# A change to a kernel

A Trainium2 kernel in raw Bass. Each change is traced through the code before it is run; then its result is given, and at the end why.

## The inputs

From the reference program:

~~~python
kernel_name = 'mk_conv_seq_d4_conv_nchw512_r2_ba6bea'
~~~

The reference program's inputs, by name, type and shape:

~~~text
x: float32 [8, 256, 32, 32]
L0_conv_gn_w: float32 [256]
L0_conv_gn_b: float32 [256]
L0_conv_qkv_w: float32 [768, 256]
L0_conv_qkv_b: float32 [768]
L0_conv_proj_w: float32 [256, 256]
L0_conv_proj_b: float32 [256]
L1_conv_pre_g: float32 [256]
L1_conv_pre_b: float32 [256]
L1_conv_norm_g: float32 [256]
L1_conv_norm_b: float32 [256]
L1_conv_post_g: float32 [256]
L1_conv_post_b: float32 [256]
L1_conv_pos_emb: float32 [1, 256, 32, 32]
L1_conv_wq: float32 [256, 256]
L1_conv_wk: float32 [256, 256]
L1_conv_wv: float32 [256, 256]
L1_conv_wq0: float32 [128, 256]
L1_conv_wq1: float32 [128, 256]
L1_conv_wk0: float32 [128, 256]
L1_conv_wk1: float32 [128, 256]
L1_conv_wv0: float32 [128, 256]
L1_conv_wv1: float32 [128, 256]
L1_conv_sa_w1: float32 [32, 256, 1, 1]
L1_conv_sa_b1: float32 [32]
L1_conv_sa_w2: float32 [32, 32, 3, 3]
L1_conv_sa_b2: float32 [32]
L1_conv_sa_w3: float32 [1, 32, 1, 1]
L1_conv_sa_b3: float32 [1]
L1_conv_ff_w1: float32 [256, 512]
L1_conv_ff_b1: float32 [256]
L1_conv_ff_w2: float32 [256, 256]
L1_conv_ff_b2: float32 [256]
L1_conv_out_w: float32 [256, 256]
L1_conv_out_b: float32 [256]
L2_conv_gn_w: float32 [256]
L2_conv_gn_b: float32 [256]
L2_conv_qkv_w: float32 [768, 256]
L2_conv_qkv_b: float32 [768]
L2_conv_proj_w: float32 [256, 256]
L2_conv_proj_b: float32 [256]
L3_conv_gn_w: float32 [256]
L3_conv_gn_b: float32 [256]
L3_conv_qkv_w: float32 [768, 256]
L3_conv_qkv_b: float32 [768]
L3_conv_out_w: float32 [256, 256]
L3_conv_out_b: float32 [256]
~~~

## The kernel

This version passes the check below. Parts that the changes do not touch are left out, as marked.

~~~python
from contextlib import ExitStack
import numpy as np
import concourse.bass as bass
from concourse import mybir
F32 = mybir.dt.float32
F32R = mybir.dt.float32r
ALU = mybir.AluOpType
ACT = mybir.ActivationFunctionType
AX = mybir.AxisListType
P = 128
SAMPLES = 8
C = 256
CT = C // P
SIDE = 32
T = SIDE * SIDE
HALF = 512
NH = T // HALF
KT = T // P
D = 32
GROUP = 4
QT = HALF // P
PACK = []
# ... lines 23 to 33 left out
AT = {}
# ... lines 35 to 38 left out
COLS = _c
class Attention:
    def __init__(self, name, wide, units, ctiles, scale, biased, lead, spread):
        self.name, self.wide, self.units, self.ctiles = name, wide, units, ctiles
        self.scale, self.biased = scale, biased
        self.lead, self.spread = lead, spread
        self.items = 4 if wide else KT
        self.tiles = 1 if wide else 2
        self.slots = self.items // 2 if wide else self.items
        self.maxima = 4 * NH if wide else GROUP * QT * NH
        self.steps = [(u, qh) for u in range(units) for qh in range(NH)] if wide else \
                     [(g, qh) for qh in range(NH) for g in range(units)]
        assert sum(lead) == sum(spread) == self.maxima
NARROW_LEAD, NARROW_SPREAD = [0, 0, 6, 6, 6, 14], [5, 5, 5, 5, 5, 5, 2, 0]
PAIRS = 3
P_RING = 3
HEAD_SCALE = 1.0 / float(np.sqrt(D))
ATT0 = Attention("0", False, 2, 1, HEAD_SCALE, True, NARROW_LEAD, NARROW_SPREAD)
ATT1 = Attention("1", False, 2, 1, HEAD_SCALE, False, NARROW_LEAD, NARROW_SPREAD)
ATTM = Attention("m", True, 2, 1, 1.0 / float(np.sqrt(P)), False, [0, 0, 2, 2, 2, 2], [0, 4, 4, 0])
ATT2 = Attention("2", False, 2, 1, HEAD_SCALE, True, NARROW_LEAD, NARROW_SPREAD)
ATT3 = Attention("3", True, 1, 2, 1.0 / float(np.sqrt(C)), True, [0, 0, 0, 0, 4, 4], [0, 4, 4, 0])
LAYERS = (ATT0, ATT1, ATTM, ATT2, ATT3)
NORMS = 6
N_STEPS = sum(len(a.steps) for a in LAYERS)
N_TILES = sum(6 + len(a.steps) * a.items * a.tiles for a in LAYERS) + 3 * NH + 4 + 3 * NH
N_MX = sum(len(a.steps) * (a.maxima + 1 + a.wide) for a in LAYERS) + 2 * NORMS
N_SLOTS = sum(len(a.steps) * a.slots for a in LAYERS)
assert N_TILES % 2 == 0 and N_MX % 2 == 0 and N_SLOTS % P_RING == 0
PER = {
    "tile_full": N_TILES, "tile_read0": N_TILES // 2, "tile_read1": N_TILES // 2,
    "mx_full": N_MX, "mx_read": N_MX,
    "p_used": N_SLOTS, "p_summed": sum(len(a.steps) * a.slots for a in LAYERS if a.wide),
    "pair_ready": PAIRS * sum(len(a.steps) for a in LAYERS if not a.wide),
    "pair_used": PAIRS * sum(len(a.steps) for a in LAYERS if not a.wide), "border": 1,
    "acc_ready": sum(len(a.steps) for a in LAYERS if a.wide),
    "av_read": N_STEPS, "av_normed": N_STEPS, "nm_ready": N_STEPS, "row_ready": 16 * N_STEPS,
    "hi_ready": 4 * len(LAYERS),
# ... lines 77 to 81 left out
class Count:
    def __init__(self, b):
        self.b, self.n = b, {}
    def next(self, name, k=1):
        self.n[name] = self.n.get(name, 0) + k
        return self.at(name, self.n[name])
    def at(self, name, n):
        return self.b * PER[name] + n
    def tile(self):
        self.n["tile"] = self.n.get("tile", -1) + 1
        return self.n["tile"]
    def tile_free(self, n):
        return self.at("tile_read0", n // 2)
    def tile_read(self, n):
        return self.at("tile_read0", n // 2 + 1)
    def tile_full(self, n):
        return self.at("tile_full", n + 1)
    def mx(self, k=1):
        self.n["mx"] = self.n.get("mx", -1) + k
        return self.n["mx"]
def build_program(nc, x, pos, pack, out, vec_per_sample):
    PER["vec"] = vec_per_sample
    ctx = ExitStack()
    with ctx:
        def sb(name, shape, dt=F32):
            return ctx.enter_context(nc.sbuf_tensor(name, shape, dt))
        W = sb("weights", [P, COLS])
        ONES = sb("ones", [P, P])
        ONEROW = sb("one_row", [1, P], F32R)
        POWER = sb("power", [P, 2])
        BOUT = sb("folded_bias", [P, 3, CT])
        X = sb("x_res", [P, CT, T])
        A = sb("act_a", [P, CT, T])
        H = sb("act_h", [P, CT, T])
        E = sb("act_e", [P, CT, T])
        AO = sb("att_out", [P, CT, T])
        Q0 = sb("q_hi0", [P, T], F32R)
        K0 = sb("k_hi0", [P, T], F32R)
        VT = sb("v_tokens", [P, KT, C])
        QS = sb("q_stack", [P, NH, 2 * GROUP, HALF], F32R)
        KS = sb("k_stack", [P, 2 * GROUP, T], F32R)
        PR = sb("probs", [P, P_RING, 4, HALF])
        PAIR = sb("probs_pair", [P, 4, HALF])
        NOTE = sb("note", [P, 2])
        PAUSE = sb("pause", [P, 1])
        MC = sb("max_cols", [P, GROUP * QT, NH])
        NM = sb("neg_max", [P, GROUP * QT])
        NT_ = sb("neg_max_t", [GROUP * QT, P], F32R)
        AVS = sb("av_copy", [P, 2, HALF])
        RC = sb("recip", [P, HALF])
        ST = sb("stats", [P, CT, NH, 6])
        MV = sb("mean_var", [P, CT, 2])
        GM = sb("group_mean", [P, CT])
        DV = sb("deviation", [P, CT])
        SQ = sb("dev_squared", [P, CT])
        VV = sb("var_plus", [P, CT])
        VS = sb("group_var", [P, CT])
        VE = sb("var_eps", [P, CT])
        RS = sb("rstd", [P, CT])
        GA = sb("gn_scale", [P, CT])
        GB = sb("gn_shift", [P, CT])
        GT = sb("gn_shift_neg", [P, CT])
        WT = [ctx.enter_context(nc.psum_tensor(f"work{i}", [P, 2, HALF], F32)) for i in range(2)]
        AVP = ctx.enter_context(nc.psum_tensor("av", [P, HALF], F32))
        AV2 = ctx.enter_context(nc.psum_tensor("av2_or_sums", [P, HALF], F32))
        MX = [ctx.enter_context(nc.psum_tensor(f"mx{i}", [P, HALF], F32)) for i in range(2)]
        ACC = PAIR[:, 0, :]
        EDGE = SIDE + 2
        S1 = PAIR[0:3 * D, :, :].rearrange("p a b -> p (a b)")[:, 0:EDGE * EDGE].rearrange("p (r c) -> p r c", c=EDGE)
        PRF = PR[:, :, :, :].rearrange("p a b c -> p (a b c)")
        QSF = QS[:, :, :, :].rearrange("p a h n -> p (a h n)")
        S2 = PRF[0:D, 0:T]
        NR = KS[0:1, 0, :].rearrange("o (a n) -> o a n", a=2)
        NARROW_PARTS = {("q", "hi", 0): Q0[:, :], ("k", "hi", 0): K0[:, :]}
# ... lines 156 to 158 left out
        WIDE_PARTS = {(o, part, g): QSF[:, (4 * i + 2 * j + g) * T:(4 * i + 2 * j + g + 1) * T]
                      for i, part in enumerate(("hi", "lo")) for j, o in enumerate("qk") for g in range(2)}
        S = {n: ctx.enter_context(nc.semaphore(n)) for n in PER}
        consts = ctx.enter_context(nc.semaphore("consts"))
        folded_mm = ctx.enter_context(nc.semaphore("folded_mm"))
        folded = ctx.enter_context(nc.semaphore("folded"))
        CONSTS = 5
        def w(name, parts=P):
            a, n = AT[name]
            return W[0:parts, a:a + n]
        def wcol(name, i, parts=P, base=0):
            a, _ = AT[name]
            return W[base:base + parts, a + i:a + i + 1]
        def read(slot):
            return S[f"tile_read{slot}"]
        block = ctx.enter_context(nc.Block())
        @block.sync
        def _(sp):
# ... lines 177 to 179 left out
            with sp.Fori(0, SAMPLES) as b:
                c = Count(b)
                def stacks(att):
                    tiles = [c.tile() for _ in range(6)]
# ... lines 184 to 198 left out
                def rows(att):
                    for u, qh in att.steps:
                        n = c.mx(att.maxima + 1)
                        sp.wait_ge(S["mx_read"], c.at("mx_read", n + 1))
                        sp.dma_start(QS[96:97, qh, GROUP * u:GROUP * u + GROUP, :]
                                     .rearrange("o h (a n) -> o (h a) n", n=P).bitcast(F32),
                                     NT_[:, :].bitcast(F32)).then_inc(S["row_ready"], 16)
                        for _ in range(att.items * att.tiles):
                            c.tile()
                def wide_rows(att):
                    steps = len(att.steps)
                    for s in range(steps):
                        if s >= 2:
                            c.mx(1)
                        n = c.mx(att.maxima + 1)
                        sp.wait_ge(S["mx_read"], c.at("mx_read", n + 1))
                        sp.dma_start(NR[0:1, s % 2, :].rearrange("o (a n) -> o a n", n=P).bitcast(F32),
                                     NT_[0:QT, :].bitcast(F32)).then_inc(S["row_ready"], 16)
                        for _ in range(att.items * att.tiles):
                            c.tile()
                    c.mx(min(2, steps))
# ... lines 220 to 222 left out
                for _ in range(NH + 4):
                    c.tile()
# ... lines 225 to 229 left out
                for _ in range(3 * NH):
                    n = c.tile()
                sp.wait_ge(read(n % 2), c.tile_read(n))
                sp.dma_start(H[:, :, :], x[(b + 1) % SAMPLES].rearrange("(t p) n -> p t n", p=P))\
                  .then_inc(S["x_loaded"], 16)
# ... lines 235 to 238 left out
                for _ in range(NH):
                    c.tile()
# ... lines 241 to 243 left out
                for _ in range(NH):
                    n = c.tile()
                    sp.wait_ge(read(n % 2), c.tile_read(n))
                sp.dma_start(out[b].rearrange("(t p) n -> p t n", p=P), X[:, :, :]).then_inc(S["x_res_free"], 16)
            sp.wait_ge(S["x_res_free"], 16 * (SAMPLES + 1))
# ... lines 249 to 251 left out
        def _(pool):
# ... lines 253 to 258 left out
            with pool.Fori(0, SAMPLES) as b:
                c = Count(b)
                def rstd():
                    pool.wait_ge(S["gn_var"], c.next("gn_var"))
                    pool.tensor_tensor(RS[:, :], VE[:, :], POWER[:, :], ALU.pow).then_inc(S["gn_rstd"], 1)
                def pairs(att):
                    for _ in range(6):
                        c.tile()
                    for _ in att.steps:
                        for i in range(att.items):
                            made = [c.tile() for _ in range(att.tiles)]
                            m = slot[0]
                            slot[0] += 1
                            if i % 2 == 1 and i < 2 * PAIRS:
                                for n in made:
                                    pool.wait_ge(read(n % 2), c.tile_read(n))
                                if pair[0]:
                                    pool.wait_ge(S["pair_used"], c.at("pair_used", pair[0]))
                                pair[0] += 1
                                pool.tensor_tensor(PAIR[:, :, :].rearrange("p a b -> p (a b)"),
                                                   PR[:, (m - 1) % P_RING, :, :].rearrange("p a b -> p (a b)"),
                                                   PR[:, m % P_RING, :, :].rearrange("p a b -> p (a b)"), ALU.add)\
                                    .then_inc(S["pair_ready"], 1)
                def skip(att):
                    for _ in range(6 + len(att.steps) * att.items * att.tiles):
                        c.tile()
                    slot[0] += len(att.steps) * att.slots
                slot, pair = [0], [0]
                rstd()
                pairs(ATT0)
                pool.wait_ge(S["p_used"], c.at("p_used", slot[0]))
                pool.memset(S1, 0.0).then_inc(S["border"], 1)
                rstd()
                rstd()
                for _ in range(NH + 4):
                    c.tile()
                pairs(ATT1)
                skip(ATTM)
                for _ in range(3 * NH):
                    c.tile()
# ... lines 299 to 303 left out
        def _(act):
            act.wait_ge(S["x_res_free"], 16)
            act.wait_ge(consts, CONSTS)
            with act.Fori(0, SAMPLES) as b:
# ... lines 308 to 311 left out
                def qkv(att):
                    for i in range(6):
                        n = c.tile()
                        act.wait_ge(S["tile_full"], c.tile_full(n))
                        src = WT[n % 2][:, :, :].rearrange("p a b -> p (a b)")
                        if i < 4:
                            g, o = i // 2, "qk"[i % 2]
                            dst = (WIDE_PARTS if att.wide else NARROW_PARTS)[o, "hi", g]
                            if att.biased:
                                ins = act.activation(dst, src, ACT.Identity, bias=wcol(f"b{o}{att.name}", g))
                            else:
                                ins = act.activation(dst, src, ACT.Identity)
                            ins.then_inc(S["hi_ready"], 1)
                        else:
                            k = 4 * (i - 4)
                            act.activation(VT[:, k:k + 4, :].rearrange("p a b -> p (a b)"), src, ACT.Identity)\
                               .then_inc(read(n % 2), 1)
                def evacuate(att):
                    act.wait_ge(S["p_used"], c.at("p_used", slot_end[0]))
                    if steps[0]:
                        act.wait_ge(S["av_normed"], c.at("av_normed", steps[0]))
                    second = AV2 if (not att.wide or att.ctiles == 2) else None
                    if second is None:
                        act.activation(AVS[:, 0, :], AVP[:, :], ACT.Identity).then_inc(S["av_read"], 1)
                    else:
                        act.activation(AVS[:, 0, :], AVP[:, :], ACT.Identity)
                        act.activation(AVS[:, 1, :], second[:, :], ACT.Identity).then_inc(S["av_read"], 1)
                    steps[0] += 1
                slot_end = [0]
                def attention(att):
                    first_slot, first_sum = slot[0], summed[0]
                    for s in range(len(att.steps)):
                        for i in range(att.items):
                            for t in range(att.tiles):
                                half = i % 2 if att.wide else t
                                if half == 0 and slot[0] >= P_RING:
                                    act.wait_ge(S["p_used"], c.at("p_used", slot[0] - P_RING + 1))
                                    if att.wide and slot[0] - first_slot >= P_RING:
                                        act.wait_ge(S["p_summed"], c.at("p_summed", summed[0] - P_RING + 1))
                                if half == 0 and not att.wide:
                                    if s == 0 and i == 1:
                                        act.wait_ge(S["stack_ready1"], c.next("stack_ready1", 16 * 24))
                                    if i in (3, 5, 7):
                                        act.wait_ge(S["pair_ready"], c.next("pair_ready"))
                                n = c.tile()
                                act.wait_ge(S["tile_full"], c.tile_full(n))
                                act.activation(PR[:, slot[0] % P_RING, 2 * half:2 * half + 2, :], WT[n % 2][:, :, :],
                                               ACT.Exp, scale=att.scale).then_inc(read(n % 2), 1)
                                if half == 1:
                                    slot[0] += 1
                                    if att.wide:
                                        summed[0] += 1
                            if i == 0 and s > 0:
                                evacuate(att)
                        slot_end[0] = slot[0]
                    evacuate(att)
                for att in LAYERS:
                    qkv(att)
                    attention(att)
                    if att in (ATT0, ATT2, ATT3):
                        for _ in range(NH):
                            c.tile()
                    if att is ATT0:
                        act.wait_ge(S["border"], c.next("border"))
                        n = c.tile()
                        act.wait_ge(S["tile_full"], c.tile_full(n))
                        for j in range(3):
                            ins = act.activation(
                                S1[D * j:D * j + D, 1:SIDE + 1, 2 - j:2 - j + SIDE],
                                WT[n % 2][D * j:D * j + D, :, :].rearrange("p a (r c) -> p (a r) c", c=SIDE),
                                ACT.Silu, bias=wcol("bsa1", 0, D, D * j))
                        ins.then_inc(read(n % 2), 1)
                        n = c.tile()
                        act.wait_ge(S["tile_full"], c.tile_full(n))
                        act.activation(S2[:, :], WT[n % 2][0:D, :, :].rearrange("p a b -> p (a b)"), ACT.Silu,
                                       bias=wcol("bsa2", 0, D)).then_inc(read(n % 2), 1)
                        for nh in range(NH):
                            n = c.tile()
# ... lines 390 to 392 left out
                    if att is ATTM:
                        for dst, bias, func in ((H, "bff1", ACT.Silu), (E, "bff2", ACT.Identity),
                                                (A, "bffo", ACT.Identity)):
                            for nh in range(NH):
                                n = c.tile()
# ... lines 398 to 403 left out
        def _(dve):
# ... lines 405 to 411 left out
            with dve.Fori(0, SAMPLES) as b:
                c = Count(b)
                def chain(ins):
                    ins.then_inc(S["vec"], 1)
                    dve.wait_ge(S["vec"], c.next("vec"))
# ... lines 417 to 444 left out
                def apply_to(src, dst):
                    def apply(t, scale, shift):
                        dve.tensor_scalar(dst[:, t, :], src[:, t, :], scale, shift, ALU.mult, ALU.add)\
                           .then_inc(S["act_ready"], 1)
                        c.next("act_ready")
                    return apply
                def maxima(att, k):
                    for _ in range(k):
                        n = c.mx()
                        i = mi[0]
                        mi[0] += 1
                        dve.wait_ge(S["mx_full"], c.at("mx_full", n + 1))
                        if att.wide:
                            col, kh = i // NH, i % NH
                        else:
                            qt, kh, j = i // (NH * GROUP), i // GROUP % NH, i % GROUP
                            col = j * QT + qt
                        dve.tensor_reduce(MC[:, col, kh:kh + 1], MX[n % 2][:, :], AX.X, ALU.max)\
                           .then_inc(S["mx_read"], 1)
                    if mi[0] == att.maxima and k:
                        cols = QT if att.wide else GROUP * QT
                        dve.wait_ge(S["mx_read"], c.at("mx_read", n + 1))
                        dve.tensor_reduce(NM[:, 0:cols], MC[:, 0:cols, :], AX.X, ALU.max, negate=True)\
                           .then_inc(S["nm_ready"], 1)
                        c.next("nm_ready")
                mi = [0]
                def columns(att):
                    cols = QT if att.wide else GROUP * QT
                    n = c.mx()
                    if c.n.get("row_ready"):
                        dve.wait_ge(S["row_ready"], c.at("row_ready", c.n["row_ready"]))
                    dve.wait_ge(S["mx_full"], c.at("mx_full", n + 1))
                    dve.tensor_copy(NT_[0:cols, :], MX[n % 2][0:cols, 0:P]).then_inc(S["mx_read"], 1)
                    c.next("row_ready", 16)
                    mi[0] = 0
                def qkv(att):
                    parts = WIDE_PARTS if att.wide else NARROW_PARTS
                    for i in range(6):
                        n = c.tile()
                        if i < 4:
                            g, o = i // 2, "qk"[i % 2]
                            dve.wait_ge(S["hi_ready"], c.next("hi_ready"))
                            dve.scalar_tensor_tensor(
                                out=parts[o, "lo", g], in0=WT[n % 2][:, :, :].rearrange("p a b -> p (a b)"),
                                scalar=wcol(f"b{o}{att.name}", g) if att.biased else 0.0,
                                in1=parts[o, "hi", g].bitcast(F32), op0=ALU.add, op1=ALU.subtract)\
                                .then_inc(read(n % 2), 1)
                        maxima(att, att.lead[i])
                    columns(att)
                def normalize(att, s, dst):
                    u, qh = att.steps[s]
                    cols = slice(qh * HALF, (qh + 1) * HALF)
                    if att.wide:
                        n = c.mx()
                        dve.wait_ge(S["mx_full"], c.at("mx_full", n + 1))
                        dve.reciprocal(RC[:, :], MX[n % 2][:, :]).then_inc(S["mx_read"], 1)
                        dve.wait_ge(S["mx_read"], c.at("mx_read", n + 1))
                        dve.wait_ge(S["av_read"], c.next("av_read"))
                    else:
                        dve.wait_ge(S["av_read"], c.next("av_read"))
                        chain(dve.reciprocal(RC[:, :], AVS[:, 1, :]))
                    for d in range(att.ctiles):
                        ins = dve.tensor_tensor(dst[:, u + d, cols], AVS[:, d, :], RC[:, :], ALU.mult)
                    ins.then_inc(S["av_normed"], 1)
                def accumulate(att, i):
                    n = c.tile()
                    dve.wait_ge(read(n % 2), c.tile_read(n))
                    half, m = i % 2, wide_slot[0]
                    for jj in range(2):
# ... lines 514 to 522 left out
                        elif half == 1 and jj == 1:
                            ins.then_inc(S["p_summed"], 1)
                            dve.wait_ge(S["p_summed"], c.at("p_summed", c.n.get("p_summed", 0) + 1))
                        else:
                            chain(ins)
# ... lines 528 to 531 left out
                def slot_at(m):
                    return (m + slots_before[0]) % P_RING
                slots_before = [0]
                def attention(att, dst):
                    wide_slot[0] = 0
                    steps = len(att.steps)
                    slots_before[0] = sum(len(a.steps) * a.slots for a in LAYERS[:LAYERS.index(att)])
                    for s in range(steps):
                        for i in range(att.items):
                            if s + 1 < steps:
                                maxima(att, att.spread[i])
                                if i == att.items - 1:
                                    columns(att)
                            if s > 0 and i == (0 if att.wide else att.items - 1 if s + 1 < steps else 0):
                                normalize(att, s - 1, dst)
                            if att.wide:
                                accumulate(att, i)
                            else:
                                c.tile()
                                c.tile()
                    normalize(att, steps - 1, dst)
                def project(i, residual):
                    for nh in range(NH):
                        n = c.tile()
                        dve.wait_ge(S["tile_full"], c.tile_full(n))
                        for m in range(CT):
                            cols = slice(nh * HALF, (nh + 1) * HALF)
                            ins = dve.scalar_tensor_tensor(out=X[:, m, cols], in0=WT[n % 2][:, m, :],
                                                           scalar=BOUT[:, i, m:m + 1], in1=residual[:, m, cols],
                                                           op0=ALU.add, op1=ALU.add)
                        ins.then_inc(read(n % 2), 1)
                    dve.wait_ge(read(n % 2), c.tile_read(n))
# ... lines 564 to 569 left out
                def apply_pre(t, scale, shift):
                    chain(dve.tensor_scalar(A[:, t, :], X[:, t, :], scale, shift, ALU.mult, ALU.add))
                    dve.tensor_tensor(A[:, t, :], A[:, t, :], E[:, t, :], ALU.add).then_inc(S["act_ready"], 1)
                    c.next("act_ready")
                    dve.wait_ge(S["act_ready"], c.at("act_ready", c.n["act_ready"]))
# ... lines 575 to 577 left out
                for _ in range(2):
                    c.tile()
                for nh in range(NH):
                    n = c.tile()
# ... lines 582 to 590 left out
                for _ in range(2 * NH):
                    c.tile()
                for nh in range(NH):
                    n = c.tile()
                    dve.wait_ge(read(n % 2), c.tile_read(n))
                def apply_post(t, scale, shift):
                    chain(dve.scalar_tensor_tensor(out=X[:, t, :], in0=A[:, t, :], scalar=scale, in1=X[:, t, :],
                                                   op0=ALU.mult, op1=ALU.add))
                    chain(dve.tensor_scalar(X[:, t, :], X[:, t, :], shift, None, ALU.add))
# ... lines 600 to 613 left out
        def _(pe):
            def mm(dst, lhsT, rhs, start, stop, **kw):
                return nc.tensor.matmul(dst, lhsT, rhs, start=start, stop=stop, **kw)
# ... lines 617 to 627 left out
            with pe.Fori(0, SAMPLES) as b:
                c = Count(b)
                def new_tile():
                    n = c.tile()
                    if n >= 2:
                        pe.wait_ge(read(n % 2), c.tile_free(n))
                    return n, WT[n % 2]
                def new_bank():
                    n = c.mx()
                    if n >= 2:
                        pe.wait_ge(S["mx_read"], c.at("mx_read", n - 1))
                    return MX[n % 2]
                def group_means():
                    bank = new_bank()
                    pe.wait_ge(S["gn_mean"], c.next("gn_mean"))
                    mm(bank[:, 0:CT], w("gmean"), MV[:, :, 0], True, True).then_inc(S["mx_full"], 1)
                    bank = new_bank()
                    pe.wait_ge(S["gn_dev"], c.next("gn_dev"))
                    mm(bank[:, 0:CT], w("gmean"), VV[:, :], True, True).then_inc(S["mx_full"], 1)
                mi = [0]
                def maxima(att, s, k):
                    for _ in range(k):
                        u, qh = att.steps[s]
                        i = mi[0]
                        mi[0] += 1
                        bank = new_bank()
                        if att.wide:
                            qt, kh = i // NH, i % NH
                            q0 = qh * HALF + qt * P
                            for ct in range(att.ctiles):
                                ins = mm(bank[:, :], WIDE_PARTS["q", "hi", u + ct][:, q0:q0 + P],
                                         WIDE_PARTS["k", "hi", u + ct][:, kh * HALF:(kh + 1) * HALF],
                                         ct == 0, ct == att.ctiles - 1)
                        else:
                            qt, kh, j = i // (NH * GROUP), i // GROUP % NH, i % GROUP
                            q0 = qh * HALF + qt * P
                            if s == 0:
                                r = slice(D * j, D * j + D)
                                ins = mm(bank[:, :], Q0[r, q0:q0 + P], K0[r, kh * HALF:(kh + 1) * HALF], True, True,
                                         tile_position=(D * j, 0))
                            else:
                                h = GROUP * u + j
                                ins = mm(bank[:, :], QS[0:96, qh, h, qt * P:(qt + 1) * P],
                                         KS[0:96, h, kh * HALF:(kh + 1) * HALF], True, True)
                        ins.then_inc(S["mx_full"], 1)
                def columns(att):
                    cols = QT if att.wide else GROUP * QT
                    bank = new_bank()
                    pe.wait_ge(S["nm_ready"], c.next("nm_ready"))
                    nc.tensor.transpose(bank[0:cols, 0:P], NM[:, 0:cols], w("ident")).then_inc(S["mx_full"], 1)
                    mi[0] = 0
                def qkv(att, src_q, src_kv, wq, wk, wv):
                    tiles = []
                    for i in range(6):
                        n, tile = new_tile()
                        tiles.append(n)
                        if i < 4:
                            g, src, wt = i // 2, (src_q, src_kv)[i % 2], w((wq, wk)[i % 2])
                            wt = wt.rearrange("p (g k n) -> p g k n", g=2, k=CT)
                            for nh in range(NH):
                                for k in range(CT):
                                    ins = mm(tile[:, nh, :], wt[:, g, k, :], src[:, k, nh * HALF:(nh + 1) * HALF],
                                             k == 0, k == CT - 1)
                        else:
                            wt = w(wv).rearrange("p (k n) -> p k n", k=CT)
                            for t in range(4):
                                tok = (4 * (i - 4) + t) * P
                                for k in range(CT):
                                    ins = mm(tile[:, t // 2, t % 2 * C:(t % 2 + 1) * C], src_kv[:, k, tok:tok + P],
                                             wt[:, k, :], k == 0, k == CT - 1)
                        ins.then_inc(S["tile_full"], 1)
                        if att.lead[i]:
                            if mi[0] == 0:
                                for t in tiles[2:4] if att.ctiles == 2 else tiles[:2]:
                                    pe.wait_ge(read(t % 2), c.tile_read(t))
                            maxima(att, 0, att.lead[i])
                    columns(att)
                    for t in tiles[4:]:
                        pe.wait_ge(read(t % 2), c.tile_read(t))
                    if not att.wide:
                        pe.wait_ge(S["stack_ready0"], c.next("stack_ready0", 16 * 24))
                def scores(att, s, i, between):
                    u, qh = att.steps[s]
                    qs = slice(qh * HALF, (qh + 1) * HALF)
# ... lines 712 to 736 left out
                def values(att, s, i, made, between):
                    u, _ = att.steps[s]
                    for n in made:
                        pe.wait_ge(read(n % 2), c.tile_read(n))
                    if i == 0:
                        if step[0]:
                            pe.wait_ge(S["av_read"], c.at("av_read", step[0]))
                        step[0] += 1
                    pt = PR[:, slot[0] % P_RING, :, :]
                    if att.wide:
                        for jj in range(2):
# ... lines 748 to 752 left out
                            if jj == 1 and i % 2 == 1:
                                ins.then_inc(S["p_used"], 1)
                                slot[0] += 1
                            between()
                        if i == att.items - 1:
                            bank = new_bank()
                            pe.wait_ge(S["acc_ready"], c.next("acc_ready"))
                            mm(bank[:, :], ONES[:, :], ACC, True, True).then_inc(S["mx_full"], 1)
                        return
                    def sums(p, start, stop):
                        for j in range(GROUP):
                            ins = mm(AV2[D * j:D * j + D, :], ONES[:, 0:D], p[:, j, :], start, stop,
                                     tile_position=(0, D * j))
                        return ins
                    for j in range(GROUP):
                        h = GROUP * u + j
                        ins = mm(AVP[D * j:D * j + D, :], VT[:, i, D * h:D * h + D], pt[:, j, :], i == 0,
                                 i == KT - 1, tile_position=(0, D * j))
                    if i < 2 * PAIRS:
                        ins.then_inc(S["p_used"], 1)
                    between()
                    if i % 2 == 1 and i >= 3:
                        pe.wait_ge(S["pair_ready"], c.next("pair_ready"))
                        sums(PAIR, i == 3, False).then_inc(S["pair_used"], 1)
                    between()
                    if i >= 2 * PAIRS:
                        sums(pt, False, i == KT - 1).then_inc(S["p_used"], 1)
                    slot[0] += 1
                def attention(att):
                    behind = None
                    for s in range(len(att.steps)):
                        for i in range(att.items):
                            more = s + 1 < len(att.steps)
                            if i == 0:
                                pe.wait_ge(S["row_ready"], c.next("row_ready", 16))
                                if s == 1 and not att.wide:
                                    pe.wait_ge(S["stack_ready1"], c.next("stack_ready1", 16 * 24))
                            if more and i == att.items - 1:
                                columns(att)
                            left = [att.spread[i] if more else 0]
                            def between():
                                if left[0]:
                                    left[0] -= 1
                                    maxima(att, s + 1, 1)
                            made = scores(att, s, i, between)
                            if behind is not None:
                                if att.wide and i == 0:
                                    maxima(att, s + 1, left[0])
                                    left[0] = 0
                                values(att, *behind, between)
                            if left[0]:
                                maxima(att, s + 1, left[0])
                            behind = (s, i, made)
                    values(att, *behind, lambda: None)
                def dense(srcs, weights, ready):
                    wt = w(weights).rearrange("p (k n) -> p k n", n=C)
                    made = []
                    for nh in range(NH):
                        n, tile = new_tile()
                        if nh == 0:
                            ready()
                        made.append(n)
                        for m in range(CT):
                            for k in range(CT * len(srcs)):
                                ins = mm(tile[:, m, :], wt[:, k, m * P:(m + 1) * P],
                                         srcs[k // CT][:, k % CT, nh * HALF:(nh + 1) * HALF],
                                         k == 0, k == CT * len(srcs) - 1)
                        ins.then_inc(S["tile_full"], 1)
                    return made
                def normed():
                    pe.wait_ge(S["av_normed"], c.at("av_normed", step[0]))
                def wait_tiles(made):
                    def ready():
                        for n in made:
                            pe.wait_ge(read(n % 2), c.tile_read(n))
                    return ready
                group_means()
                pe.wait_ge(S["act_ready"], c.next("act_ready", 2))
                qkv(ATT0, A, A, "wq0", "wk0", "wv0")
                attention(ATT0)
                dense([AO], "wp0", normed)
                group_means()
                n, tile = new_tile()
                pe.wait_ge(S["act_ready"], c.next("act_ready", 2))
                w1 = w("sa1").rearrange("p (k n) -> p k n", k=CT)
                for nh in range(NH):
# ... lines 839 to 842 left out
                group_means()
                pe.wait_ge(read(n % 2), c.tile_read(n))
                n, tile = new_tile()
                w2 = w("sa2", 3 * D).rearrange("p (k n) -> p k n", k=3)
# ... lines 847 to 851 left out
                ins.then_inc(S["tile_full"], 1)
                pe.wait_ge(read(n % 2), c.tile_read(n))
                for nh in range(NH):
                    n, tile = new_tile()
                    mm(tile[:, 0, :], w("sa3", D), S2[:, nh * HALF:(nh + 1) * HALF], True, True)\
                        .then_inc(S["tile_full"], 1)
                pe.wait_ge(S["act_ready"], c.next("act_ready", 2))
                qkv(ATT1, H, H, "wq1", "wk1", "wv1")
                attention(ATT1)
                pe.wait_ge(S["act_ready"], c.next("act_ready", 2))
                qkv(ATTM, E, H, "mq", "mk", "mv")
                attention(ATTM)
                made = dense([AO, A], "ff1", normed)
                made = dense([H], "ff2", wait_tiles(made))
                dense([E], "ffo", wait_tiles(made))
                group_means()
                group_means()
                pe.wait_ge(S["act_ready"], c.next("act_ready", 2))
                qkv(ATT2, A, A, "wq2", "wk2", "wv2")
                attention(ATT2)
                dense([AO], "wp2", normed)
                group_means()
                pe.wait_ge(S["act_ready"], c.next("act_ready", 2))
                qkv(ATT3, A, A, "wq3", "wk3", "wv3")
                attention(ATT3)
                dense([AO], "wp3", normed)
                total.update(c.n)
            assert total["tile"] + 1 == N_TILES and total["mx"] + 1 == N_MX, (total, N_TILES, N_MX)
def lay_out(a):
    f = np.float32
    def rows(m, order):
        return np.asarray(m)[order]
    def stationary(m):
        return np.asarray(m).reshape(2, P, CT, P).transpose(3, 0, 2, 1).reshape(P, -1)
    def moving(m):
        m = np.asarray(m)
        return m.reshape(m.shape[0], -1, P).transpose(2, 1, 0).reshape(P, -1)
    def cols(v):
        return np.asarray(v).reshape(CT, P).T
    def padded(m):
        m = np.asarray(m)
        return np.concatenate([m, np.zeros((P - m.shape[0], m.shape[1]), f)])
    heads = np.arange(3 * C).reshape(C // D, 3, D)
    split = [heads[:, i].reshape(-1) for i in range(3)]
    plain = [np.arange(C) + i * C for i in range(3)]
    v = {}
    for l, order, proj in (("0", split, "proj"), ("2", split, "proj"), ("3", plain, "out")):
        wt, bs = a[f"L{l}_conv_qkv_w"], a[f"L{l}_conv_qkv_b"]
        v[f"wq{l}"], v[f"wk{l}"] = (stationary(rows(wt, order[i])) for i in range(2))
        v[f"wv{l}"] = moving(rows(wt, order[2]))
        v[f"wp{l}"] = moving(a[f"L{l}_conv_{proj}_w"])
        for i, n in enumerate(("bq", "bk", "bv")):
            v[f"{n}{l}"] = cols(rows(bs, order[i]))
        v[f"bp{l}"] = cols(a[f"L{l}_conv_{proj}_b"])
        v[f"gw{l}"], v[f"gb{l}"] = cols(a[f"L{l}_conv_gn_w"]), cols(a[f"L{l}_conv_gn_b"])
    one = {k[8:]: np.asarray(x) for k, x in a.items() if k.startswith("L1_conv_")}
    v["wq1"], v["wk1"], v["wv1"] = stationary(one["wq"]), stationary(one["wk"]), moving(one["wv"])
    v["mq"] = stationary(np.concatenate([one["wq0"], one["wq1"]]))
    v["mk"] = stationary(np.concatenate([one["wk0"], one["wk1"]]))
    v["mv"] = moving(np.concatenate([one["wv0"], one["wv1"]]))
    v["ff1"], v["ff2"], v["ffo"] = moving(one["ff_w1"]), moving(one["ff_w2"]), moving(one["out_w"])
    v["sa1"] = moving(np.tile(one["sa_w1"].reshape(D, C), (3, 1)))
    v["sa2"] = padded(one["sa_w2"].transpose(3, 1, 2, 0).reshape(3 * D, 3 * D))
    v["sa3"] = padded(np.tile(one["sa_w3"].reshape(1, D), (P, 1)).T)
    v["ident"] = np.eye(P, dtype=f)
    v["gmean"] = np.kron(np.eye(P // 8, dtype=f), np.full((8, 8), 1 / 8, f))
    for n in ("pre", "norm", "post"):
        v[f"gw{n}"], v[f"gb{n}"] = cols(one[f"{n}_g"]), cols(one[f"{n}_b"])
    v["bsa1"] = padded(np.tile(one["sa_b1"], 3)[:, None])
    v["bsa2"] = padded(one["sa_b2"][:, None])
    v["bsa3"] = np.tile(one["sa_b3"], P)[:, None]
    v["bff1"], v["bff2"], v["bffo"] = cols(one["ff_b1"]), cols(one["ff_b2"]), cols(one["out_b"])
    for n, width in PACK:
        assert v[n].shape == (P, width), (n, v[n].shape)
    return np.ascontiguousarray(np.concatenate([v[n] for n, _ in PACK], axis=1))
def kernel(**inputs):
# ... lines 928 to 935 left out
    args = [nc.dram_tensor(n, v.shape, F32, kind="ExternalInput").ap() for n, v in arrays.items()]
    out = nc.dram_tensor("out_dram", (SAMPLES, C, T), F32, kind="ExternalOutput").ap()
# ... lines 938 to 940 left out
VEC = 90
~~~

## The check

Each version is built for the chip and then run in the instruction-level simulator with its race detector on. The run must end, and the outputs must be finite and agree with the reference within bounds. A version can fail by a data race, a semaphore race, a deadlock, NaN or inf, wrong values, a read of memory that it has not written, or a refusal by the build. The simulator fills memory that was never written with NaN and refuses most reads of bytes that still belong to an earlier tile.

## Change 1, to the kernel above

~~~diff
--- before.py
+++ after.py
@@ -49,7 +49,9 @@
         self.steps = [(u, qh) for u in range(units) for qh in range(NH)] if wide else \
                      [(g, qh) for qh in range(NH) for g in range(units)]
         assert sum(lead) == sum(spread) == self.maxima
-NARROW_LEAD, NARROW_SPREAD = [0, 0, 6, 6, 6, 14], [5, 5, 5, 5, 5, 5, 2, 0]
+    def pairs(self, s):
+        return PAIRS if s + 1 < len(self.steps) and not self.wide else 0
+NARROW_LEAD, NARROW_SPREAD = [0, 0, 0, 8, 8, 16], [5, 5, 5, 5, 4, 4, 4, 0]
 PAIRS = 3
 P_RING = 3
 HEAD_SCALE = 1.0 / float(np.sqrt(D))
@@ -69,8 +71,8 @@
     "tile_full": N_TILES, "tile_read0": N_TILES // 2, "tile_read1": N_TILES // 2,
     "mx_full": N_MX, "mx_read": N_MX,
     "p_used": N_SLOTS, "p_summed": sum(len(a.steps) * a.slots for a in LAYERS if a.wide),
-    "pair_ready": PAIRS * sum(len(a.steps) for a in LAYERS if not a.wide),
-    "pair_used": PAIRS * sum(len(a.steps) for a in LAYERS if not a.wide), "border": 1,
+    "pair_ready": sum(a.pairs(s) for a in LAYERS for s in range(len(a.steps))),
+    "pair_used": sum(a.pairs(s) for a in LAYERS for s in range(len(a.steps))), "border": 1,
     "acc_ready": sum(len(a.steps) for a in LAYERS if a.wide),
     "av_read": N_STEPS, "av_normed": N_STEPS, "nm_ready": N_STEPS, "row_ready": 16 * N_STEPS,
     "hi_ready": 4 * len(LAYERS),
@@ -264,12 +266,12 @@
                 def pairs(att):
                     for _ in range(6):
                         c.tile()
-                    for _ in att.steps:
+                    for s in range(len(att.steps)):
                         for i in range(att.items):
                             made = [c.tile() for _ in range(att.tiles)]
                             m = slot[0]
                             slot[0] += 1
-                            if i % 2 == 1 and i < 2 * PAIRS:
+                            if i % 2 == 1 and i < 2 * att.pairs(s):
                                 for n in made:
                                     pool.wait_ge(read(n % 2), c.tile_read(n))
                                 if pair[0]:
@@ -351,7 +353,7 @@
                                 if half == 0 and not att.wide:
                                     if s == 0 and i == 1:
                                         act.wait_ge(S["stack_ready1"], c.next("stack_ready1", 16 * 24))
-                                    if i in (3, 5, 7):
+                                    if i % 2 == 1 and 0 < i // 2 <= att.pairs(s):
                                         act.wait_ge(S["pair_ready"], c.next("pair_ready"))
                                 n = c.tile()
                                 act.wait_ge(S["tile_full"], c.tile_full(n))
@@ -681,11 +683,20 @@
                     for i in range(6):
                         n, tile = new_tile()
                         tiles.append(n)
+                        if att.lead[i] and mi[0] == 0:
+                            for t in tiles[2:4] if att.ctiles == 2 else tiles[:2]:
+                                pe.wait_ge(read(t % 2), c.tile_read(t))
+                        left = [att.lead[i]]
+                        def between(k):
+                            k = min(k, left[0])
+                            left[0] -= k
+                            maxima(att, 0, k)
                         if i < 4:
                             g, src, wt = i // 2, (src_q, src_kv)[i % 2], w((wq, wk)[i % 2])
                             wt = wt.rearrange("p (g k n) -> p g k n", g=2, k=CT)
                             for nh in range(NH):
                                 for k in range(CT):
+                                    between(2)
                                     ins = mm(tile[:, nh, :], wt[:, g, k, :], src[:, k, nh * HALF:(nh + 1) * HALF],
                                              k == 0, k == CT - 1)
                         else:
@@ -693,14 +704,11 @@
                             for t in range(4):
                                 tok = (4 * (i - 4) + t) * P
                                 for k in range(CT):
+                                    between(1)
                                     ins = mm(tile[:, t // 2, t % 2 * C:(t % 2 + 1) * C], src_kv[:, k, tok:tok + P],
                                              wt[:, k, :], k == 0, k == CT - 1)
                         ins.then_inc(S["tile_full"], 1)
-                        if att.lead[i]:
-                            if mi[0] == 0:
-                                for t in tiles[2:4] if att.ctiles == 2 else tiles[:2]:
-                                    pe.wait_ge(read(t % 2), c.tile_read(t))
-                            maxima(att, 0, att.lead[i])
+                        between(left[0])
                     columns(att)
                     for t in tiles[4:]:
                         pe.wait_ge(read(t % 2), c.tile_read(t))
@@ -768,15 +776,16 @@
                         h = GROUP * u + j
                         ins = mm(AVP[D * j:D * j + D, :], VT[:, i, D * h:D * h + D], pt[:, j, :], i == 0,
                                  i == KT - 1, tile_position=(0, D * j))
-                    if i < 2 * PAIRS:
+                    paired = 2 * att.pairs(s)
+                    if i < paired:
                         ins.then_inc(S["p_used"], 1)
                     between()
-                    if i % 2 == 1 and i >= 3:
+                    if i % 2 == 1 and 0 < i // 2 <= paired // 2:
                         pe.wait_ge(S["pair_ready"], c.next("pair_ready"))
                         sums(PAIR, i == 3, False).then_inc(S["pair_used"], 1)
                     between()
-                    if i >= 2 * PAIRS:
-                        sums(pt, False, i == KT - 1).then_inc(S["p_used"], 1)
+                    if i >= paired:
+                        sums(pt, i == 0, i == KT - 1).then_inc(S["p_used"], 1)
                     slot[0] += 1
                 def attention(att):
                     behind = None
@@ -809,8 +818,7 @@
                     made = []
                     for nh in range(NH):
                         n, tile = new_tile()
-                        if nh == 0:
-                            ready()
+                        ready(nh)
                         made.append(n)
                         for m in range(CT):
                             for k in range(CT * len(srcs)):
@@ -819,18 +827,19 @@
                                          k == 0, k == CT * len(srcs) - 1)
                         ins.then_inc(S["tile_full"], 1)
                     return made
-                def normed():
-                    pe.wait_ge(S["av_normed"], c.at("av_normed", step[0]))
+                def normed(half_steps):
+                    def ready(nh):
+                        pe.wait_ge(S["av_normed"], c.at("av_normed", step[0] - (0 if nh else half_steps)))
+                    return ready
                 def wait_tiles(made):
-                    def ready():
-                        for n in made:
-                            pe.wait_ge(read(n % 2), c.tile_read(n))
+                    def ready(nh):
+                        pe.wait_ge(read(made[nh] % 2), c.tile_read(made[nh]))
                     return ready
                 group_means()
                 pe.wait_ge(S["act_ready"], c.next("act_ready", 2))
                 qkv(ATT0, A, A, "wq0", "wk0", "wv0")
                 attention(ATT0)
-                dense([AO], "wp0", normed)
+                dense([AO], "wp0", normed(2))
                 group_means()
                 n, tile = new_tile()
                 pe.wait_ge(S["act_ready"], c.next("act_ready", 2))
@@ -861,7 +870,7 @@
                 pe.wait_ge(S["act_ready"], c.next("act_ready", 2))
                 qkv(ATTM, E, H, "mq", "mk", "mv")
                 attention(ATTM)
-                made = dense([AO, A], "ff1", normed)
+                made = dense([AO, A], "ff1", normed(1))
                 made = dense([H], "ff2", wait_tiles(made))
                 dense([E], "ffo", wait_tiles(made))
                 group_means()
@@ -869,12 +878,12 @@
                 pe.wait_ge(S["act_ready"], c.next("act_ready", 2))
                 qkv(ATT2, A, A, "wq2", "wk2", "wv2")
                 attention(ATT2)
-                dense([AO], "wp2", normed)
+                dense([AO], "wp2", normed(2))
                 group_means()
                 pe.wait_ge(S["act_ready"], c.next("act_ready", 2))
                 qkv(ATT3, A, A, "wq3", "wk3", "wv3")
                 attention(ATT3)
-                dense([AO], "wp3", normed)
+                dense([AO], "wp3", normed(1))
                 total.update(c.n)
             assert total["tile"] + 1 == N_TILES and total["mx"] + 1 == N_MX, (total, N_TILES, N_MX)
 def lay_out(a):
~~~

### Trace

1. The diff, hunk by hunk.
 - `Attention.pairs(s)` is new. NARROW_LEAD becomes [0,0,0,8,8,16] and NARROW_SPREAD becomes [5,5,5,5,4,4,4,0].
 - The PER sizes of `pair_ready` and `pair_used` change.
 - Pool: the pair loop takes its bound per step (PAIR, PR, `pair_ready`).
 - ACT: the `pair_ready` condition changes (guards the PR ring).
 - PE `qkv`: the wait on the q/k tiles moves before the tile's matmuls, and maxima are interleaved through `between(k)` (MX banks, WT tiles, `mx_full`, `mx_read`, `tile_full`).
 - PE `values`: the last step of a narrow layer sums directly from PR (AV2, `p_used`).
 - PE `dense`, `normed`, `wait_tiles`: waits are now per half (`av_normed`, `tile_read`).
 - Call sites take `normed(2)` or `normed(1)`.

2. Constants. The lead sums to 8+8+16 = 32 and the spread to 5·4+4·3 = 32. `maxima` is 4·4·2 = 32, so the assert holds. DVE issues the final NM reduce when `mi[0] == 32 and k`. This falls at lead index 5 (k=16) and at spread index 6 (k=4). `columns` follows on both engines at i=5 of qkv and i=7 of attention. The counts agree.

3. Pair counts. A narrow layer has 4 steps, with pairs 3,3,3,0 = 9, and three narrow layers give PER 27. Pool makes pairs at i=1,3,5 for s=0..2. ACT waits at i=3,5,7, since 0 < i//2 ≤ 3 excludes i=1. PE consumes at i=3,5,7. In s=3 none of them acts. Producers and consumers agree for the printed layers; the Pool lines for the later layers are left out.

4. PR ring in the unpaired step. Is a slot reused while sums still read it? For s=3, `paired` is 0, so `p_used` is attached only to `sums(pt, ...)`, which follows the AVP matmuls. The Trainium skill's tensor engine page says that matmuls complete in program order. ACT's wait `p_used >= slot-P_RING+1` therefore covers both readers. At i=0 of s=3, ACT overwrites item 5 of s=2. Pool read it for pair 2, and ACT waited for that pair at i=7 of s=2. Closed by these waits.

5. AV2 start flag. At s=3, i=0 the call is `sums(pt, True, False)`, at i=1..6 False/False, and at i=7 stop. Each j writes its own 32-partition quadrant, so one start does not clear another's bits. The previous contents of AV2 are evacuated before this: at i==0 `values` waits on `av_read`, which ACT increments after copying `second`. In steps s=0..2 the start is still the pair sum at i=3. Fine.

6. PE qkv, tiles 0 to 2 of ATT0, sample 0. `group_means` took mx indices 0 and 1. Lead is 0 for i=0,1,2, so `between` runs with k=0 and issues nothing. At i=2, `new_tile` waits for tile 0 to be read. PE then fills tile 2 and increments `tile_full` to 3.

7. PE qkv, i=3. `new_tile` gives n=3 and waits for tile 1 to be read. Since lead[3]=8 and mi=0, PE waits on the reads of tiles[:2], which are tiles 0 and 1. DVE increments these after writing the lo parts, and ACT wrote Q0 and K0 before `hi_ready`. Operand readiness for the first maxima is therefore in order. Then the loop over (nh,k):
 - (0,0): `between(2)` issues maxima 0 and 1. `new_bank` gives n=2, waiting mx_read ≥ 1, and n=3, waiting mx_read ≥ 2. Both are met by DVE's reads of the two group means. Then one matmul into WT[1].
 - (0,1): `between(2)` asks for maximum 2 with n=4, hence `pe.wait_ge(S["mx_read"], 3)`. That needs DVE to have reduced maximum 0 (mx index 2).

8. Can DVE supply mx_read = 3 at that point? DVE's `qkv` is not in the diff and is printed whole. Per trip it runs `dve.wait_ge(S["hi_ready"], c.next("hi_ready"))`, the `scalar_tensor_tensor`, and only then `maxima(att, att.lead[i])`.
 - Trips 0,1,2: hi_ready 1,2,3, with leads 0,0,0, so no MX reduction.
 - Trip 3: it waits for hi_ready ≥ 4 first. The eight reductions come after that.
 
 So DVE reduces maximum 0 only after hi_ready = 4.

9. Who raises hi_ready to 4? Only ACT's `qkv` at i=3, after `act.wait_ge(S["tile_full"], c.tile_full(n))` with n=3, i.e. tile_full ≥ 4. That fourth increment is PE's `ins.then_inc(S["tile_full"], 1)` after the last of the four matmuls of tile 3. PE stands before the second of them.

10. The loop of waits is this: PE waits for mx_read 3, from DVE. DVE waits for hi_ready 4, from ACT. ACT waits for tile_full 4, from PE. Could an extra increment break it? `mx_read` has one increment per mx index on DVE, and PER equates N_MX with them. The two norm reads give 2, and index 2 belongs to maximum 0. `tile_full` is incremented only by finished PE tiles. The left-out norm lines come before DVE's qkv and can hold only indices 0 and 1. Nothing escapes. In the earlier version the maxima of slot i were issued after `tile_full` of tile i, which is why the DVE order was harmless there.

11. The same hunk at i=4: DVE has no `hi_ready` wait before its maxima there, and `between(1)` feeds reductions that can proceed. ATTM: at i=2, lead 2 fits the two banks before the first matmul. At i=3, mx_read of the i=2 maxima follows tile 2, already full, so it does not block. ATT3: the lead starts at i=4 with tiles[2:4], which is fine. Only the narrow lead of 8 at i=3 exceeds two banks inside a q/k tile.

12. Dense waits. ATT0 steps are ordered (g,qh) by qh, so `step[0]-2` covers both g of half 0. ATTM's order is (u,qh) per u: step-1 covers (0,0),(0,1),(1,0), so half 0 is complete. ATT3 has one unit, and step-1 covers qh=0 with both ctiles. `wait_tiles` per nh: half nh of the source comes from tile made[nh], as ACT processes it, though those ACT lines are partly left out. In the printed lines these waits match their data.

13. Weighing. The cycle of steps 7–10 arises in sample 0, in the first layer, on every schedule, because each engine follows its own program order. No race or wrong value from the printed lines precedes it: the first two maxima have ordered operands and free banks. The direct sums and the per-half waits hold up, but the run would not reach them. The expected result is a deadlock with PE, DVE and ACT all waiting at tile 3 of ATT0's qkv.

Verdict before the run: it deadlocks (chance of passing: 2 in 100).

### Result

The version deadlocked.

~~~text
DeadlockException: Deadlock detected!
simulate(): machine quiescent with 9 timeline(s) still parked — deadlock:
  Core 0: PE waits for DVE, DVE waits for ACT, ACT waits for PE.
  The program has branches, so an instruction said to be still to come may never run.
  Core 0: PE is stuck at I-5006 (Matmult, kernel.py:618): mx_read (Sem104) is 2 and must be >= 3. DVE I-2224 (TensorCopy, kernel.py:431) adds 1 on each pass of its loop, and DVE is stuck in that loop at I-2273; 467 more instructions would add to it.
  Core 0: DVE is stuck at I-2273 (TensorScalarPtr, kernel.py:489): hi_ready (Sem115) is 3 and must be >= 4. ACT I-612 (Activation, kernel.py:323) adds 1 on each pass of its loop, and ACT is stuck in that loop at I-624; 19 more instructions would add to it.
  Core 0: ACT is stuck at I-624 (Activation, kernel.py:323): tile_full (Sem100) is 3 and must be >= 4. PE I-4975 (Matmult, kernel.py:618) adds 1 on each pass of its loop, and PE is stuck in that loop at I-5006; 261 more instructions would add to it.
  Core 0: SP is stuck at I-94 (DMACopy, kernel.py:197): tile_read1 (Sem102) is 1 and must be >= 2. ACT I-632 (Activation, kernel.py:329) would add 1, but comes 4 instructions after I-624, where ACT is stuck; 130 more instructions would add to it.
  Core 0: PL is stuck at I-358 (E
~~~

## Trying a fix

Steps 7 to 10 found it: PE parks at `mx_read` 2 of 3, DVE at `hi_ready` 3 of 4, ACT at `tile_full` 3 of 4. DVE must reduce a slot's maxima before awaiting that slot's high part, matching PE's interleaved order. The message is cut at Pool.

~~~diff
--- before.py
+++ after.py
@@ -484,4 +484,5 @@
                     for i in range(6):
                         n = c.tile()
+                        maxima(att, att.lead[i])
                         if i < 4:
                             g, o = i // 2, "qk"[i % 2]
@@ -492,5 +493,4 @@
                                 in1=parts[o, "hi", g].bitcast(F32), op0=ALU.add, op1=ALU.subtract)\
                                 .then_inc(read(n % 2), 1)
-                        maxima(att, att.lead[i])
                     columns(att)
                 def normalize(att, s, dst):
~~~

At narrow slot 3 the eight reductions need only tiles 0 and 1, which DVE has already read, so PE can finish tile 3 and release ACT and then DVE. ATTM's slots 2 and 3 follow the same order, and no count changes. PE's per-half waits, direct sums and pair counts hold in the printed code. The remaining risk is a race these hid, or one in left-out stack and projection lines. Chance of passing: 85 in 100.

The patched version passed the check.

The run ended without a deadlock and the outputs agreed with the reference; the patched version was not run on a chip. The patch cures the fault and keeps PE's interleaving. In narrow slot 3 and ATTM's slots 2 and 3, DVE's low part now comes after that slot's maxima in program order. No run tested the direct sums or per-half waits alone.

## Why change 1 failed

The deciding rule is in the code: each engine waits in its own program order, and only two MX banks exist, so PE can run at most two maxima ahead of DVE's reductions. Before the change, PE issued a slot's maxima after that tile's `tile_full`, so DVE's earlier `hi_ready` wait could always be met.

A chip would hang too, since the same waits in the same program order close the loop: the hang guide in the Trainium skill lists an unsatisfiable set of semaphore waits as a cause of hangs.

The trace in hindsight. The trace's forecast was right: steps 7 to 10 are the deciding steps and hold. Step 11's reading that ATTM and ATT3 do not block agrees with the code. Steps 3, 10 and 12 touched left-out Pool, norm and ACT lines; the message confirms the count of 2 in step 10. The failing run stopped too early to test the direct sums and per-half waits of steps 4, 5 and 12, but the patched version keeps them and met no fault in the simulator.

To carry over. When more work than a ring of banks can hold is moved ahead of a tile's completion signal, check that the consumer can free the banks still needed before any of its own waits that depend on that signal. Start with the first item that finds no free bank.
